# Ordered path: edge weights recomputed in PSUM each layer from stored transposed edge attributes, with pair groups of eight and new look-ahead, lag and PSUM buffer counts

A Trainium2 kernel in Tile, reviewed for correctness before it was run.

## The reference

~~~python
import numpy as np
import jax
import jax.numpy as jnp
def _softmax(x, axis=-1):
    return jax.nn.softmax(x, axis=axis)
def _gelu(x):
    return jax.nn.gelu(x, approximate=True)
def _silu(x):
    return jax.nn.silu(x)
def _sigmoid(x):
    return jax.nn.sigmoid(x)
def _layernorm(x, axis=-1, eps=1e-05):
    m = jnp.mean(x, axis=axis, keepdims=True)
    v = jnp.var(x, axis=axis, keepdims=True)
    return (x - m) / jnp.sqrt(v + eps)
def _scatter_add(tgt, idx, src, axis=0):
    return tgt.at[idx].add(src)
def _segment_sum(src, seg, n):
    return jax.ops.segment_sum(src, seg, n)
kernel_name = 'mk_gnn_resnorm_d1_gnn_r16_c835c6'
def setup_inputs(seed: int=0):
    np.random.seed(seed)
    _w = jnp.asarray
    def _rec_inputs():
        import jax
        import jax.numpy as jnp
        _gk = jax.random.key(seed)
        x = -0.0006008 + 1.001 * jax.random.normal(jax.random.fold_in(_gk, 1), (6250, 256), jnp.float32)
        src = jax.random.randint(jax.random.fold_in(_gk, 2), (100000,), 0, 6250, jnp.int32)
        dst = jnp.minimum((6250 * jax.random.uniform(jax.random.fold_in(_gk, 3), (100000,)) ** 2.0).astype(jnp.int32), 99999)
        _o = jnp.argsort(dst, stable=True)
        src = src[_o]
        dst = dst[_o]
        edge_attr_32 = 0.000398968 + 1.00027 * jax.random.normal(jax.random.fold_in(_gk, 11), (100000, 32), jnp.float32)
        edge_type_3 = jax.random.randint(jax.random.fold_in(_gk, 13), (100000,), 0, 3, jnp.int32)
        return (x, src, dst, edge_attr_32, edge_type_3)
    x, src, dst, edge_attr_32, edge_type_3 = _rec_inputs()
    def _L0_gnn_setup():
        import jax, jax.numpy as jnp
        import numpy as np
        N_NODES = 625
        N_EDGES = 10000
        D = 256
        NUM_REL = 3
        NUM_DISTS = 32
        N_LAYERS = 3
        def _gcn_forward(x, edge_index, edge_type, edge_attr, weights, roots, biases, edge_w, edge_b):
            n = x.shape[0]
            src, dst = (edge_index[0], edge_index[1])
            ew = edge_attr @ edge_w + edge_b
            rel_masks = [(edge_type == i).astype(x.dtype) for i in range(NUM_REL)]
            inv_cnt = [1.0 / jnp.maximum(jax.ops.segment_sum(m, dst, num_segments=n), 1.0) for m in rel_masks]
            for l in range(N_LAYERS):
                residual = x
                msg = jax.nn.relu(x[src] * ew)
                out = jnp.zeros((n, D), dtype=x.dtype)
                for i in range(NUM_REL):
                    h = jax.ops.segment_sum(msg * rel_masks[i][:, None], dst, num_segments=n)
                    h = h * inv_cnt[i][:, None]
                    out = out + h @ weights[l, i]
                out = out + x @ roots[l] + biases[l]
                x = residual + jax.nn.relu(out)
            return x
        key = jax.random.key(seed)
        ks = jax.random.split(key, 12)
        s = 1.0 / np.sqrt(D)
        inp = {'x': jax.random.normal(ks[0], (N_NODES, D), dtype=jnp.float32), 'edge_index': jax.random.randint(ks[1], (2, N_EDGES), 0, N_NODES, dtype=jnp.int32), 'edge_type': jax.random.randint(ks[2], (N_EDGES,), 0, NUM_REL, dtype=jnp.int32), 'edge_attr': jax.random.normal(ks[3], (N_EDGES, NUM_DISTS), dtype=jnp.float32), 'weights': jax.random.normal(ks[4], (N_LAYERS, NUM_REL, D, D), dtype=jnp.float32) * s, 'roots': jax.random.normal(ks[5], (N_LAYERS, D, D), dtype=jnp.float32) * s, 'biases': jax.random.normal(ks[6], (N_LAYERS, D), dtype=jnp.float32) * 0.01, 'edge_w': jax.random.normal(ks[7], (NUM_DISTS, D), dtype=jnp.float32) * (1.0 / np.sqrt(NUM_DISTS)), 'edge_b': jax.random.normal(ks[8], (D,), dtype=jnp.float32) * 0.01}
        return inp
    _L0_gnn_all = _L0_gnn_setup()
    _L0_gnn_in = {k: v for k, v in _L0_gnn_all.items() if k in ('weights', 'roots', 'biases', 'edge_w', 'edge_b')}
    del _L0_gnn_all
    return {'x': x, 'src': src, 'dst': dst, 'edge_attr_32': edge_attr_32, 'edge_type_3': edge_type_3, 'L0_gnn_weights': _L0_gnn_in['weights'], 'L0_gnn_roots': _L0_gnn_in['roots'], 'L0_gnn_biases': _L0_gnn_in['biases'], 'L0_gnn_edge_w': _L0_gnn_in['edge_w'], 'L0_gnn_edge_b': _L0_gnn_in['edge_b']}
def reference(x, src, dst, edge_attr_32, edge_type_3, L0_gnn_weights, L0_gnn_roots, L0_gnn_biases, L0_gnn_edge_w, L0_gnn_edge_b):
    import jax
    import jax.numpy as jnp
    def _L0_gnn_ref(x, edge_index, edge_type, edge_attr, weights, roots, biases, edge_w, edge_b):
        import jax, jax.numpy as jnp
        import numpy as np
        N_NODES = 625
        N_EDGES = 10000
        D = 256
        NUM_REL = 3
        NUM_DISTS = 32
        N_LAYERS = 3
        def _gcn_forward(x, edge_index, edge_type, edge_attr, weights, roots, biases, edge_w, edge_b):
            n = x.shape[0]
            src, dst = (edge_index[0], edge_index[1])
            ew = edge_attr @ edge_w + edge_b
            rel_masks = [(edge_type == i).astype(x.dtype) for i in range(NUM_REL)]
            inv_cnt = [1.0 / jnp.maximum(jax.ops.segment_sum(m, dst, num_segments=n), 1.0) for m in rel_masks]
            for l in range(N_LAYERS):
                residual = x
                msg = jax.nn.relu(x[src] * ew)
                out = jnp.zeros((n, D), dtype=x.dtype)
                for i in range(NUM_REL):
                    h = jax.ops.segment_sum(msg * rel_masks[i][:, None], dst, num_segments=n)
                    h = h * inv_cnt[i][:, None]
                    out = out + h @ weights[l, i]
                out = out + x @ roots[l] + biases[l]
                x = residual + jax.nn.relu(out)
            return x
        return _gcn_forward(x, edge_index, edge_type, edge_attr, weights, roots, biases, edge_w, edge_b)
    edge_index = jnp.stack([src, dst])
    x = _layernorm(x + _L0_gnn_ref(x, edge_index, edge_type_3, edge_attr_32, L0_gnn_weights, L0_gnn_roots, L0_gnn_biases, L0_gnn_edge_w, L0_gnn_edge_b), axis=-1)
    return x
_drawn_inputs = setup_inputs
def setup_inputs(seed=0):
    import zlib
    import numpy as np
    out = dict(_drawn_inputs(seed))
    spreads = {}
    factors = {'L0_gnn_biases': 8.0, 'L0_gnn_edge_b': 8.0}
    for name, (base, spread) in spreads.items():
        noise = np.random.default_rng([zlib.crc32(name.encode()), seed]).standard_normal(out[name].shape)
        drawn = base * np.exp(spread * noise) if base else spread * noise
        out[name] = jnp.asarray(drawn.astype(out[name].dtype))
    for name, factor in factors.items():
        out[name] = (out[name] * factor).astype(out[name].dtype)
    return out
~~~

## The kernel before

This version passed the check below.

Parts that the change does not touch are left out, as marked.

~~~python
from contextlib import ExitStack
import concourse.bass as bass
import concourse.tile as tile
from concourse import mybir
from concourse.masks import make_identity
from concourse._compat import with_exitstack
F32 = mybir.dt.float32
BF = mybir.dt.bfloat16
I32 = mybir.dt.int32
AF = mybir.ActivationFunctionType
ALU = mybir.AluOpType
AX = mybir.AxisListType
PSUM = bass.MemoryType.PSUM
DRAM = bass.MemoryType.DRAM
EPS = 1e-5
def split_edges(n_edges):
    for p in range(128, 0, -1):
        if n_edges % p == 0:
            return p, n_edges // p
@with_exitstack
def general_path(
    ctx: ExitStack,
# ... lines 23 to 34 left out
):
    nc = tc.nc
    P = 128
    N, D = x.shape
    E, A = edge_attr.shape
    L, R = weights.shape[:2]
    NT = (N + P - 1) // P
    NP = NT * P
    K = R * NP
    HI = K // P
    NLAST = N - (NT - 1) * P
    EP, ET = split_edges(E)
    S = P - 1
    T = 4 * ((E // S + 1 + 3) // 4)
    ROWS = T * S + 1
    A1 = A + 1
    W = A + 3
    PAD = float(K + 1)
    DC = D // P
    NB = (R + 1) * DC
    const = ctx.enter_context(tc.tile_pool(name="const", bufs=1))
    dram = ctx.enter_context(tc.tile_pool(name="dram", bufs=1, space=DRAM))
    table = dram.tile([ROWS, W], F32, name="table")
    attr_t = dram.tile([A1, T * P], F32, name="attr_t")
    sums = dram.tile([K, D], F32, name="sums")
    x_mid = [dram.tile([N, D], F32, name=f"x_mid{l}") for l in range(L - 1)]
# ... lines 61 to 63 left out
    def after_all(ins, earlier):
        for e in earlier:
            tc.add_manual_dep(ins.ins, e.ins.name, mybir.DependencyInfo(
                mybir.DependencyClass.Sync, mybir.DependencyReason.DATA))
    ident = const.tile([P, P], F32, name="ident")
    make_identity(nc, ident)
    ident_b = const.tile([P, P], BF, name="ident_b")
    nc.vector.tensor_copy(ident_b, ident)
    iota_f = const.tile([P, P], F32, name="iota_f")
    nc.gpsimd.iota(iota_f, pattern=[[1, P]], base=0, channel_multiplier=0,
                   allow_small_or_imprecise_dtypes=True)
    rel = const.tile([P, P], F32, name="rel")
    nc.gpsimd.iota(rel, pattern=[[1, P]], base=0, channel_multiplier=-1,
                   allow_small_or_imprecise_dtypes=True)
    row_f = const.tile([P, 1], F32, name="row_f")
    nc.gpsimd.iota(row_f, pattern=[[1, 1]], base=0, channel_multiplier=1,
                   allow_small_or_imprecise_dtypes=True)
    before = const.tile([P, P], F32, name="before")
    nc.vector.tensor_scalar(before, rel, 0.0, None, op0=ALU.is_gt)
    after = const.tile([P, P], F32, name="after")
    nc.vector.tensor_scalar(after, rel, 0.0, None, op0=ALU.is_lt)
    shift = const.tile([P, P], F32, name="shift")
    nc.vector.tensor_scalar(shift, rel, 1.0, None, op0=ALU.is_equal)
    ones = const.tile([P, P], F32, name="ones")
    nc.vector.memset(ones, 1.0)
    b_sb = const.tile([1, L, D], F32, name="b_sb")
    nc.scalar.dma_start(b_sb, biases[None, :, :])
    ew_sb = const.tile([A1, D], F32, name="ew_sb")
    nc.scalar.dma_start(ew_sb[:A, :], edge_w)
    nc.scalar.dma_start(ew_sb[A:A1, :], edge_b[None, :])
    x0 = const.tile([P, NT, D], F32, name="x0")
# ... lines 95 to 99 left out
    inv = const.tile([P, HI], F32, name="inv")
    src_i = const.tile([P, T], I32, name="src_i")
    seg = const.tile([P, T], F32, name="seg")
    row_i = const.tile([P, T], I32, name="row_i")
    GA = 8
    with tc.tile_pool(name="keys", bufs=1) as keys, tc.tile_pool(name="hot", bufs=3) as hot, \
            tc.tile_pool(name="hist", bufs=1, space=PSUM) as hist_p:
        zero = keys.tile([P, 2048], F32, name="zero")
# ... lines 108 to 114 left out
        pad = keys.tile([P, W], F32, name="pad")
# ... lines 116 to 121 left out
        dst_i = keys.tile([EP, ET], I32, name="dst_i")
        nc.sync.dma_start(dst_i, dst.rearrange("(p t) -> p t", p=EP))
        typ_i = keys.tile([EP, ET], I32, name="typ_i")
        nc.sync.dma_start(typ_i, edge_type.rearrange("(p t) -> p t", p=EP))
        src_e = keys.tile([EP, ET], I32, name="src_e")
        nc.sync.dma_start(src_e, src.rearrange("(p t) -> p t", p=EP))
        lo_i = keys.tile([EP, ET], I32, name="lo_i")
        nc.vector.tensor_scalar(lo_i, dst_i, P - 1, None, op0=ALU.bitwise_and)
        hi_i = keys.tile([EP, ET], I32, name="hi_i")
        nc.vector.tensor_scalar(hi_i, dst_i, 7, None, op0=ALU.arith_shift_right)
        lo = keys.tile([EP, ET], BF, name="lo")
        nc.vector.tensor_copy(lo, lo_i)
        hi = keys.tile([EP, ET], BF, name="hi")
        nc.vector.scalar_tensor_tensor(hi, typ_i, float(NT), hi_i, op0=ALU.mult, op1=ALU.add)
        meta = keys.tile([EP, ET, 3], F32, name="meta")
        nc.vector.memset(meta[:, :, 0], 1.0)
        key = keys.tile([EP, ET], F32, name="key")
# ... lines 139 to 141 left out
        iota_b = keys.tile([P, HI if HI > P else P], BF, name="iota_b")
        nc.gpsimd.iota(iota_b, pattern=[[1, iota_b.shape[1]]], base=0, channel_multiplier=0,
                       allow_small_or_imprecise_dtypes=True)
        before_b = keys.tile([P, P], BF, name="before_b")
        nc.vector.tensor_copy(before_b, before)
        def one_hots(t0, g):
            oh_lo = hot.tile([EP, GA, P], BF, name="oh_lo")
            nc.vector.tensor_tensor(oh_lo[:, :g], iota_b[:EP, None, :P].to_broadcast([EP, g, P]),
                                    lo[:, t0:t0 + g, None].to_broadcast([EP, g, P]), op=ALU.is_equal)
            oh_hi = hot.tile([EP, GA, HI], BF, name="oh_hi")
# ... lines 152 to 154 left out
        count_p = hist_p.tile([P, HI], F32, name="count_p")
# ... lines 156 to 161 left out
        count = keys.tile([P, HI], F32, name="count")
        nc.vector.tensor_copy(count, count_p)
        least1 = keys.tile([P, HI], F32, name="least1")
        nc.vector.tensor_scalar(least1, count, 1.0, None, op0=ALU.max)
        nc.vector.reciprocal(inv, least1)
        run_a = keys.tile([P, HI], F32, name="run_a")
        run_b = keys.tile([P, HI], F32, name="run_b")
# ... lines 169 to 175 left out
        first_p = hist_p.tile([P, HI], F32, name="first_p")
        nc.tensor.matmul(first_p, before, count, start=True, stop=False)
        nc.tensor.matmul(first_p, ones, cur, start=False, stop=True)
        first = keys.tile([P, HI], F32, name="first")
        nc.vector.tensor_copy(first, first_p)
        used_p = hist_p.tile([P, HI], F32, name="used_p")
        nc.tensor.matmul(used_p, ident, first, start=True, stop=False, skip_group_check=True)
        place = keys.tile([EP, ET], F32, name="place")
        puts = []
        place_i = keys.tile([EP, ET], I32, name="place_i")
        with tc.tile_pool(name="rank", bufs=3) as rank, \
                tc.tile_pool(name="rank_p", bufs=2, space=PSUM) as rank_p:
            for t0 in range(0, ET, GA):
                g = min(GA, ET - t0)
                rec = rank.tile([EP, GA, W], F32, name="rec", bufs=4)
# ... lines 191 to 194 left out
                for h0 in range(0, g, 4):
                    h = min(4, g - h0)
                    row_p = rank_p.tile([P, 4, P], F32, name="row_p")
# ... lines 198 to 201 left out
                    lo_t = rank.tile([P, 4, P], F32, name="lo_t")
                    nc.vector.tensor_scalar(lo_t[:, :h, :EP], row_p[:, :h, :EP], row_f, None,
                                            op0=ALU.is_equal)
                    same = rank.tile([EP, 4, P], BF, name="same")
# ... lines 206 to 210 left out
                    for i0 in range(0, h, 2):
                        n = min(2, h - i0)
                        at_p = rank_p.tile([EP, 2, HI], F32, name="at_p")
                        for i in range(i0, i0 + n):
                            used = rank.tile([P, HI], F32, name="used", bufs=4)
# ... lines 216 to 223 left out
                        mine = rank.tile([EP, 2, HI], F32, name="mine")
# ... lines 225 to 235 left out
    with tc.tile_pool(name="prep1", bufs=1) as prep1, tc.tile_pool(name="prep", bufs=3) as prep, \
            tc.tile_pool(name="prep_p", bufs=2, space=PSUM) as prep_p:
        key1 = prep1.tile([P, T], F32, name="key1")
        for t0 in range(0, T, GA):
            g = min(GA, T - t0)
            rec = prep.tile([P, GA, W], F32, name="rec_s")
# ... lines 242 to 246 left out
            turned = prep.tile([A1, GA, P], F32, name="turned")
            for h0 in range(0, g, 4):
                h = min(4, g - h0)
                turn_p = prep_p.tile([A1, 4, P], F32, name="turn_p")
# ... lines 251 to 255 left out
        begins = prep1.tile([P, T, 2], F32, name="begins")
        for c0 in range(0, T, 512):
            c1 = min(T, c0 + 512)
            prev_p = prep_p.tile([P, 512], F32, name="prev_p")
# ... lines 260 to 262 left out
            seg_p = prep_p.tile([P, 512], F32, name="prev_p")
# ... lines 264 to 266 left out
        nowhere = prep1.tile([P, 1], F32, name="nowhere")
        nc.vector.tensor_scalar(nowhere, row_f, PAD, None, op0=ALU.add)
        minus = prep1.tile([P, 1], F32, name="minus")
        nc.vector.tensor_scalar(minus, nowhere, 1.0, -1.0, op0=ALU.add, op1=ALU.mult)
        done = prep1.tile([P, 1], F32, name="done")
        nc.vector.tensor_scalar(done, row_f, 0.0, None, op0=ALU.is_gt)
        for c0 in range(0, T, 200):
            c1 = min(T, c0 + 200)
            to_p = prep_p.tile([P, 200, 2], F32, name="to_p")
            for t0 in range(c0, c1, 4):
                h = min(4, c1 - t0)
                oh = prep.tile([P, 4, P], F32, name="oh_seg")
# ... lines 279 to 283 left out
            to = prep.tile([P, 200, 2], F32, name="to")
            nc.vector.tensor_copy(to[:, :c1 - c0], to_p[:, :c1 - c0])
            row_s = prep.tile([P, 200], F32, name="row_s")
# ... lines 287 to 290 left out
    state = ctx.enter_context(tc.tile_pool(name="state", bufs=1))
    x_sb = state.tile([P, NT, D], F32, name="x_sb")
    edge = ctx.enter_context(tc.tile_pool(name="edge", bufs=3))
    wpool = ctx.enter_context(tc.tile_pool(name="wpool", bufs=1))
    node = ctx.enter_context(tc.tile_pool(name="node", bufs=2))
    eps = const.tile([P, 1], F32, name="eps")
    nc.vector.memset(eps, EPS)
    def edge_phase(l, x_rows, readers):
        with tc.tile_pool(name=f"edge_p{l}", bufs=3, space=PSUM) as edge_p:
            last, puts = None, []
            for t0 in range(0, T, 2):
                if t0 % GA == 0:
                    g = min(GA, T - t0)
                    at = edge.tile([A1, GA, P], F32, name="at", bufs=2)
                    nc.sync.dma_start(at[:, :g, :].rearrange("a g p -> a (g p)"),
                                      attr_t[:, t0 * P:(t0 + g) * P])
                xs = edge.tile([P, 2, D], F32, name="xs", bufs=6)
                ew_p = edge_p.tile([P, 2, D], F32, name="ew_p")
                for i in range(2):
                    t = t0 + i
                    nc.gpsimd.indirect_dma_start(
                        out=xs[:, i, :], out_offset=None, in_=x_rows[:, :],
                        in_offset=bass.IndirectOffsetOnAxis(ap=src_i[:, t:t + 1], axis=0))
                    nc.tensor.matmul(ew_p[:, i, :], at[:, t % GA, :], ew_sb, start=True, stop=True)
                oh = edge.tile([P, 2, P], F32, name="oh")
                nc.vector.tensor_tensor(oh, iota_f[:, None, :].to_broadcast([P, 2, P]),
                                        seg[:, t0:t0 + 2, None].to_broadcast([P, 2, P]), op=ALU.is_equal)
                prod = edge.tile([P, 2, D], F32, name="prod")
                nc.vector.tensor_mul(prod, ew_p, xs)
                msg = edge.tile([P, 2, D], F32, name="msg")
                nc.scalar.activation(msg, prod, AF.Relu)
                sum_p = edge_p.tile([P, 2, D], F32, name="sum_p")
                for i in range(2):
                    if last is None:
                        nc.vector.memset(msg[0:1, 0, :], 0.0)
                    else:
                        nc.vector.tensor_copy(msg[0:1, i, :], last)
                    nc.tensor.matmul(sum_p[:, i, :], oh[:, i, :], msg[:, i, :], start=True, stop=True)
                    last = sum_p[0:1, i, :]
                res = edge.tile([P, 2, D], F32, name="res", bufs=4)
                nc.scalar.activation(res, sum_p, AF.Copy)
                for i in range(2):
                    put = nc.gpsimd.indirect_dma_start(
# ... lines 334 to 338 left out
                    puts.append(put)
        return puts
    def load_weights(l):
        w_sb = wpool.tile([P, NB, D], F32, name="w_sb")
        nc.scalar.dma_start(w_sb[:, :R * DC, :], weights[l].rearrange("r (c p) e -> p (r c) e", p=P))
        nc.scalar.dma_start(w_sb[:, R * DC:, :], roots[l].rearrange("(c p) e -> p c e", p=P))
        return w_sb
    def node_phase(l, w_sb, x_in, x_out, puts):
        loads = []
        rows = sums.rearrange("(r c p) d -> c p r d", r=R, p=P)
        with tc.tile_pool(name=f"node_p{l}", bufs=2, space=PSUM) as node_p:
            for c in range(NT):
                n = P if c < NT - 1 else NLAST
                h = node.tile([P, R, D], F32, name="h", bufs=3)
                loads.append(nc.sync.dma_start(h, rows[c]))
                after_all(loads[-1], puts)
                hs = node.tile([P, R, D], F32, name="hs")
                nc.vector.tensor_mul(hs, h, inv[:, c::NT, None].to_broadcast([P, R, D]))
                t_p = node_p.tile([P, NB, P], F32, name="t_p")
                for k in range(NB):
                    r, d = divmod(k, DC)
                    block = hs[:, r, d * P:(d + 1) * P] if r < R else x_in[:, c, d * P:(d + 1) * P]
                    nc.tensor.transpose(t_p[:, k, :], block, ident)
                t_s = node.tile([P, NB, P], F32, name="t_s")
                nc.scalar.activation(t_s[:, :NB // 2], t_p[:, :NB // 2], AF.Copy)
                nc.vector.tensor_copy(t_s[:, NB // 2:], t_p[:, NB // 2:])
                o_p = node_p.tile([P, D], F32, name="o_p")
                for k in range(NB):
                    nc.tensor.matmul(o_p, t_s[:, k, :], w_sb[:, k, :], start=(k == 0), stop=False)
                nc.tensor.matmul(o_p, ones[0:1, :], b_sb[:, l, :], start=False, stop=True)
                nc.vector.scalar_tensor_tensor(x_sb[:, c, :], o_p, 0.0, x_in[:, c, :],
                                               op0=ALU.max, op1=ALU.add)
                if x_out is not None:
                    nc.scalar.dma_start(x_out[c * P:c * P + n, :], x_sb[:n, c, :])
                    continue
                y = node.tile([P, D], F32, name="y")
                nc.vector.tensor_add(y, x_sb[:, c, :], x0[:, c, :])
                stats = node.tile([P, nc.vector.BN_STATS_DIM], F32, name="stats")
                nc.vector.bn_stats(stats, y)
                mv = node.tile([P, nc.vector.BN_AGGR_DIM], F32, name="mv")
                nc.vector.bn_aggr(mv, stats)
                std = node.tile([P, 1], F32, name="std")
                nc.scalar.activation(std, mv[:, 1:2], AF.Sqrt, bias=eps)
                rstd = node.tile([P, 1], F32, name="rstd")
                nc.vector.reciprocal(rstd, std)
                o_s = node.tile([P, D], F32, name="o_s", bufs=3)
                nc.vector.tensor_scalar(o_s, y, mv[:, 0:1], rstd, op0=ALU.subtract, op1=ALU.mult)
                nc.sync.dma_start(out[c * P:c * P + n, :], o_s[:n, :])
        return loads
    readers = zeroed
    for l in range(L):
        w_sb = load_weights(l)
        puts = edge_phase(l, x if l == 0 else x_mid[l - 1], readers)
        readers = node_phase(l, w_sb, x0 if l == 0 else x_sb, x_mid[l] if l < L - 1 else None, puts)
@with_exitstack
def ordered_path(ctx, tc, x, edge_attr, weights, roots, biases, edge_w, edge_b, out, src_i, seg, place_i, consts):
    nc = tc.nc
    P = 128
    N, D = x.shape
    E, A = edge_attr.shape
    L, R = weights.shape[:2]
    NT = (N + P - 1) // P
    T = (E + P - 1) // P
    T -= T % -2
    U = T // 2
    A1 = A + 1
    DC = D // P
    UP = P // 2
    AR = UP + A1
    WK = R * WIN
    AHEAD = 8
    order, _, moved, least, most = schedule(N, E, 1)
    reach = []
    for u, (lo, hi) in enumerate(zip(least, most)):
        if u < order[0]:
            reach.append((ASIDE + lo, ASIDE + hi))
        elif lo // RING == hi // RING:
            reach.append((lo % RING, hi % RING))
        else:
            reach.append((0, RING - 1))
    ident, ones, iota_w = consts
    dram = ctx.enter_context(tc.tile_pool(name="dram_o", bufs=1, space=DRAM))
    ew_all = dram.tile([(U + 3) // 4, P, 8 * D], F32, name="ew_all")
    x_mid = [dram.tile([N, D], F32, name=f"x_mid{l}") for l in range(L - 1)]
    big = ctx.enter_context(tc.tile_pool(name="big", bufs=1))
    ew_sb = big.tile([P, D], F32, name="ew_sb")
    for row in (0, UP):
        nc.scalar.dma_start(ew_sb[row:row + A, :], edge_w)
        nc.scalar.dma_start(ew_sb[row + A:row + A1, :], edge_b[None, :])
    x_all = big.tile([P, NT, D], F32, name="x_all")
    x_root = big.tile([P, ROOTS, D], F32, name="x_root")
    acc = big.tile([P, DC + 1, R, ASIDE + 2 * P + WIN], F32, name="acc")
    inv = big.tile([P, NT, R], F32, name="inv")
    zero = big.tile([P, 1], F32, name="zero_o")
    nc.vector.memset(zero, 0.0)
    eps = big.tile([P, 1], F32, name="eps")
    nc.vector.memset(eps, EPS)
    full_ones = big.tile([P, P], BF, name="full_ones")
    nc.vector.memset(full_ones, 1.0)
    ans = [big.tile([P, 4, 2, UP], F32, name=f"an{i}") for i in range(3)]
    for an in ans:
        nc.vector.memset(an, 0.0)
        nc.vector.memset(an[:, :, :, A:A1], 1.0)
    for c in range(DC):
        nc.vector.memset(acc[:, c], 0.0)
    nc.scalar.activation(acc[:, DC].rearrange("p r n -> p (r n)"),
                         zero.to_broadcast([P, R * (ASIDE + 2 * P + WIN)]), AF.Copy)
    nc.vector.memset(x_all[:, NT - 1, :], 0.0)
    edge = ctx.enter_context(tc.tile_pool(name="edge", bufs=2))
    wpool = ctx.enter_context(tc.tile_pool(name="wpool", bufs=1))
    o_pool = ctx.enter_context(tc.tile_pool(name="o_p", bufs=1, space=PSUM))
    r_pool = ctx.enter_context(tc.tile_pool(name="r_p", bufs=1, space=PSUM))
    groups = list(dict.fromkeys(u // 4 for u in order))
    def first_of(p, n):
        return p == 0 or order[p - 1] // n != order[p] // n
    def last_of(p, n):
        return p == U - 1 or order[p + 1] // n != order[p] // n
    def load_attrs(g):
        an = ans[groups.index(g) % 3]
        t0 = 8 * g
        full = min(8, E // P - t0)
        if full > 0:
            nc.sync.dma_start(an.rearrange("p k i a -> p (k i) a")[:, :full, :A],
                              edge_attr[t0 * P:(t0 + full) * P, :].rearrange("(g p) a -> p g a", p=P))
        if 0 <= full < 8 and (t0 + full) * P < E:
            nc.sync.dma_start(an.rearrange("p k i a -> p (k i) a")[:E - (t0 + full) * P, full, :A],
                              edge_attr[(t0 + full) * P:, :])
    def load_x(c0):
        n = min(6, NT - 1 - c0)
        if n > 0:
            nc.scalar.dma_start(x_all[:, c0:c0 + n, :], x[c0 * P:(c0 + n) * P, :].rearrange("(c p) d -> p c d", p=P))
# ... lines 470 to 472 left out
    def load_root(l):
        r_sb = wpool.tile([P, DC, D], F32, name="r_sb")
        nc.sync.dma_start(r_sb, roots[l].rearrange("(c p) e -> p c e", p=P))
        b_sb = wpool.tile([P, D], F32, name="b_sb")
        nc.sync.dma_start(b_sb, biases[l:l + 1, :].to_broadcast([P, D]))
        return r_sb, b_sb
    def load_ew(l, g):
        ew = edge.tile([P, 4, 2, D], F32, name="ew_s", bufs=3)
        if l > 0:
            n = min(4, U - 4 * g)
            nc.sync.dma_start(ew[:, :n].rearrange("p k i d -> p (k i d)"), ew_all[g, :, :n * 2 * D])
        return ew
    def layer(l, r_sb, b_sb, ews, pools):
        h_pool = pools.enter_context(tc.tile_pool(name="h_p", bufs=2 if l == 0 else 5, space=PSUM))
        if l == 0:
            ew_pool = pools.enter_context(tc.tile_pool(name="ew_p", bufs=1, space=PSUM))
            t_pool = pools.enter_context(tc.tile_pool(name="turn_p", bufs=1, space=PSUM))
        LAG = 1 if l == 0 else 3
        starts = schedule(N, E, LAG)[1]
        moved = schedule(N, E, LAG)[2]
        x_rows = x if l == 0 else x_mid[l - 1]
        w_sb = wpool.tile([P, R * DC, D], F32, name="w_sb")
        CH = DC + 1 if l == 0 else DC
        xs, ew_ps, ats, ohs, h_ps, turns, o_ps, rs = {}, {}, {}, {}, {}, {}, {}, {}
        x0s, mvs, oh_bs, t_ss, places = {}, {}, {}, {}, []
        r_next, ews_next = (None, None), {}
        def gather(u):
            xs[u] = edge.tile([P, 2, D], F32, name="xs", bufs=16)
            for i in range(2):
                t = 2 * u + i
                nc.gpsimd.indirect_dma_start(
                    out=xs[u][:, i, :], out_offset=None, in_=x_rows[:, :],
                    in_offset=bass.IndirectOffsetOnAxis(ap=src_i[:, t:t + 1], axis=0))
        def store_ew(g):
            n = min(4, U - 4 * g)
            nc.sync.dma_start(ew_all[g, :, :n * 2 * D], ews[g][:, :n].rearrange("p k i d -> p (k i d)"))
        def pairs_of(q):
            return range(min(2, U - 2 * q))
        def turn(q):
            turns[q] = t_pool.tile([P, 2, P], F32, name="turn_p")
            for k in pairs_of(q):
                nc.tensor.transpose(turns[q][:, k, :], ans[groups.index(q // 2) % 3][:, q % 2 * 2 + k].rearrange("p i a -> p (i a)"),
                                    ident)
        def keep_attrs(q):
            n = len(pairs_of(q))
            ats[q] = edge.tile([AR, 2, P], F32, name="at", bufs=1)
            nc.scalar.activation(ats[q][:, :n], turns[q][:AR, :n, :], AF.Copy)
        def make_ew(q):
            ew_ps[q] = ew_pool.tile([P, 2, 2, D], F32, name="ew_p")
            for k in pairs_of(q):
                for i in range(2):
                    nc.tensor.matmul(ew_ps[q][:, i, k, :], ats[q][i * UP:i * UP + A1, k, :],
                                     ew_sb[i * UP:i * UP + A1, :], start=True, stop=True)
        def keep_ew(q):
            if q // 2 not in ews:
                ews[q // 2] = load_ew(0, q // 2)
            for k in pairs_of(q):
                nc.scalar.activation(ews[q // 2][:, q % 2 * 2 + k], ew_ps[q][:, :, k, :], AF.Copy)
        def weigh(u):
            nc.vector.tensor_mul(xs[u], ews[u // 4][:, u % 4], xs[u])
        def bound(u):
            nc.scalar.activation(xs[u], xs[u], AF.Relu)
        def one_hot(u):
            ohs[u] = edge.tile([P, 2, WK], F32, name="oh", bufs=6)
            nc.vector.tensor_tensor(ohs[u], iota_w[:, None, :].to_broadcast([P, 2, WK]),
                                    seg[:, 2 * u:2 * u + 2, None].to_broadcast([P, 2, WK]), op=ALU.is_equal)
            if l == 0:
                oh_bs[u] = edge.tile([P, 2, WK], BF, name="oh_b", bufs=6)
                nc.scalar.activation(oh_bs[u], ohs[u], AF.Copy)
        def reduce(u):
            h_ps[u] = h_pool.tile([P, DC + 1, WK], F32, name="h_p")
            for d in range(CH):
                for i in range(2):
                    nc.tensor.matmul(h_ps[u][:, d, :], xs[u][:, i, d * P:(d + 1) * P] if d < DC else full_ones,
                                     (ohs if d < DC else oh_bs)[u][:, i, :], start=(i == 0), stop=(i == 1))
        def add(u):
            if places[:1] != [u // 8]:
                u0 = u // 8 * 8
                k = min(4, -(-(U - u0) // 2))
                _, packed = nc.values_load_multi_w_load_instructions(
                    place_i[0:1, u0 // 2:u0 // 2 + k], engines=[mybir.EngineType.DVE], min_val=0, max_val=PACK * PACK - 1,
                    skip_runtime_bounds_check_because="each half is a place in acc")
                places[:] = [u // 8]
                for v in packed:
                    places.extend([v & (PACK - 1), v >> PACK.bit_length() - 1])
            place = nc.s_assert_within(places[1 + u % 8], *reach[u],
                                       skip_runtime_bounds_check_because="it is a place in acc")
            there = acc[:, :CH, :, bass.ds(place, WIN)]
            nc.vector.tensor_tensor(there, h_ps[u][:, :CH].rearrange("p c (r w) -> p c r w", r=R), there, op=ALU.add)
        def root_turn(c):
            rs[c] = r_pool.tile([P, 2, DC * P], F32, name="r_p")
            for d in range(DC):
                nc.tensor.transpose(rs[c][:, 0, d * P:(d + 1) * P], x_all[:, c, d * P:(d + 1) * P], ident)
        def root_turned(c):
            t_ss[c] = edge.tile([P, DC, P], F32, name="t_s", bufs=1)
            nc.scalar.activation(t_ss[c], rs[c][:, 0, :], AF.Copy)
        def root_mul(c):
            for d in range(DC):
                nc.tensor.matmul(rs[c][:, 1, :], t_ss[c][:, d, :], r_sb[:, d, :], start=(d == 0), stop=(d == DC - 1))
        def root_keep(c):
            nc.vector.tensor_add(x_root[:, at_root[c], :], rs[c][:, 1, :], b_sb)
            if l == L - 1:
                nc.vector.tensor_add(x_all[:, c, :], x_all[:, c, :], x0s[c])
        def node_mul(c, part):
            n = min(P, N - c * P)
            slot = slot_of(c)
            if part == 0:
                o_ps[c] = o_pool.tile([P, 4, D], F32, name="o_p")
            o_p = o_ps[c]
            for r in ((0, 1), (2,))[part]:
                for d in range(DC):
                    nc.tensor.matmul(o_p[:n, r, :], acc[:, d, r, slot:slot + n], w_sb[:, r * DC + d, :],
                                     start=(d == 0), stop=(d == DC - 1))
            if l == 0 and part == 1:
                for r in range(R):
                    nc.tensor.transpose(o_p[:n, 3, r:r + 1], acc[0:1, DC, r, slot:slot + n], ident[0:1, 0:1])
        def slot_of(c):
            return c % (RING // P) * P if c > 1 else ASIDE + c * P
        def move():
            there = acc[:, :CH, :, ASIDE + P:ASIDE + 2 * P]
# ... lines 593 to 595 left out
        def clear(slot):
            nc.scalar.activation(acc[:, :CH, :, slot:slot + P],
                                 zero[:, :, None, None].to_broadcast([P, CH, R, P]), AF.Copy)
            if slot == 0:
                nc.scalar.activation(acc[:, :CH, :, RING:ASIDE], zero[:, :, None, None].to_broadcast([P, CH, R, WIN]),
                                     AF.Copy)
        def node_end(c):
            n = min(P, N - c * P)
            o_p = o_ps[c]
            if l == 0:
                nc.vector.tensor_scalar(inv[:n, c, :], o_p[:n, 3, :R], 1.0, None, op0=ALU.max)
# ... lines 607 to 611 left out
            if l < L - 1:
                nc.sync.dma_start(x_mid[l][c * P:c * P + n, :], x_all[:n, c, :])
                return
            stats = edge.tile([P, nc.vector.BN_STATS_DIM], F32, name="stats")
            nc.vector.bn_stats(stats[:n], x_all[:n, c, :])
            mv = mvs[c] = edge.tile([P, nc.vector.BN_AGGR_DIM + 1], F32, name="mv")
            nc.vector.bn_aggr(mv[:n, :nc.vector.BN_AGGR_DIM], stats[:n])
            nc.scalar.activation(mv[:n, 2:3], mv[:n, 1:2], AF.Sqrt, bias=eps[:n])
        def norm(c):
            n = min(P, N - c * P)
            mv = mvs[c]
            nc.vector.reciprocal(mv[:n, 1:2], mv[:n, 2:3])
            nc.vector.tensor_scalar(x_all[:n, c, :], x_all[:n, c, :], mv[:n, 0:1], mv[:n, 1:2],
                                    op0=ALU.subtract, op1=ALU.mult)
            nc.sync.dma_start(out[c * P:c * P + n, :], x_all[:n, c, :])
        def load_x0(c):
            n = min(P, N - c * P)
            x0s[c] = edge.tile([P, D], F32, name="x0", bufs=2)
            if n < P:
                nc.vector.memset(x0s[c], 0.0)
            nc.sync.dma_start(x0s[c][:n, :], x[c * P:c * P + n, :])
        node_at = {s: c for c, s in enumerate(starts)}
        turns_of = [node_at[s] for s in sorted(node_at)]
# ... lines 635 to 643 left out
        for it in range(-9, max(starts) + 6):
            def pair(k):
                return order[it + k] if 0 <= it + k < U else None
            if pair(AHEAD) is not None:
                gather(pair(AHEAD))
            if l == 0 and pair(9) is not None and first_of(it + 9, 4):
                load_attrs(pair(9) // 4)
            if l > 0 and pair(AHEAD) is not None and pair(AHEAD) // 4 not in ews:
                ews[pair(AHEAD) // 4] = load_ew(l, pair(AHEAD) // 4)
            if l == 0 and it >= -4 and (it + 4) % 20 == 0 and (it + 4) // 20 * 6 < NT - 1:
                load_x((it + 4) // 20 * 6)
            if it == 10:
                nc.sync.dma_start(w_sb, weights[l].rearrange("r (c p) e -> p (r c) e", p=P))
            if l == L - 1 and it + 2 in root_at:
                load_x0(root_at[it + 2])
            if l < L - 1 and it == U - 10:
                r_next = load_root(l + 1)
            if l < L - 1 and U <= it < U + 2:
                ews_next[groups[it - U]] = load_ew(l + 1, groups[it - U])
            if pair(0) is not None:
                reduce(pair(0))
            if pair(3) is not None:
                weigh(pair(3))
                bound(pair(3))
            if pair(-LAG) is not None:
                add(pair(-LAG))
            if l == 0:
                for k, work in ((4, keep_ew), (5, make_ew), (6, keep_attrs), (7, turn)):
                    if pair(k) is not None and first_of(it + k, 2):
                        work(pair(k) // 2)
                if pair(3) is not None and last_of(it + 3, 4):
                    store_ew(pair(3) // 4)
            if it in root_at:
                root_turn(root_at[it])
            if it - 1 in root_at:
# ... lines 679 to 685 left out
            if it - 2 == moved:
                clear(P)
            if it + 1 in node_at and slot_of(node_at[it + 1]) == 0:
                wrap()
            if it in node_at:
# ... lines 691 to 693 left out
            if it - 3 in node_at:
                node_end(node_at[it - 3])
                clear(slot_of(node_at[it - 3]))
            if it - 4 in node_at and l == L - 1:
                norm(node_at[it - 4])
            if pair(3) is not None:
                one_hot(pair(3))
        return (*r_next, ews_next)
    with tc.manual_schedule():
        state = (*load_root(0), {})
        for l in range(L):
            with ExitStack() as pools:
                state = layer(l, *state, pools)
WIN = 40
RING = 1024
ASIDE = RING + WIN
ROOTS = 16
PACK = 2048
def schedule(N, E, lag):
    P = 128
    U = -(-E // (2 * P))
    NT = -(-N // P)
    done = []
    for c in range(NT):
        edges = E * min(1.0, (P * (c + 1) / N) ** 0.5)
        done.append(U if c == NT - 1 else min(U, -(-int(edges) // (2 * P)) + 4))
    K = -(-done[0] // 4) * 4
    order = list(range(K, U)) + list(range(K - 1, -1, -1))
    moved = done[1] - K + lag
    starts = [0] * NT
    step = moved
    for c in range(2, NT):
        step = starts[c] = max(done[c] - K + lag + 1, step + 4)
    whole = U - int(0.55 * K)
    starts[1] = max(whole + lag, step + 4)
    starts[0] = max(U + lag - 1, starts[1] + 4)
    node = lambda e: int(N * min(1.0, max(0.0, e / E)) ** 2)
    least = [node(2 * P * u - 1024) for u in range(U)]
    most = [node(2 * P * u + 1024) for u in range(U)]
    for p, u in enumerate(order, lag):
        if u >= K:
            assert all(p <= starts[c] or least[u] >= P * (c + 1) for c in range(2, NT))
            assert p <= moved or least[u] >= 2 * P
            assert all(p < starts[c] or least[u] >= P * c for c in range(8, NT, 8))
            for b in range(RING // P + 1, (most[u] + WIN - 1) // P + 1):
                assert (moved + 2 if b - RING // P == 1 else starts[b - RING // P] + 3) < p
        else:
            assert most[u] <= 2 * P and (p <= starts[1] or most[u] + WIN <= P)
    return order, starts, moved, least, most
@with_exitstack
def kernel_body(ctx, tc, x, src, dst, edge_attr, edge_type, weights, roots, biases, edge_w,
                            edge_b, out):
    nc = tc.nc
    P = 128
    N, D = x.shape
    E = src.shape[0]
    NT = (N + P - 1) // P
    J = 7
    Q = -(-E // (P * J))
    TC = Q * J
    T = (E + P - 1) // P
    T -= T % -2
    U = T // 2
    WK = 3 * WIN
    K = schedule(N, E, 1)[0][0]
    keep = ctx.enter_context(tc.tile_pool(name="keep", bufs=1))
    ident = keep.tile([P, P], F32, name="ident_o")
    make_identity(nc, ident)
    ones = keep.tile([1, P], F32, name="ones_o")
    nc.vector.memset(ones, 1.0)
    iota_w = keep.tile([P, WK], F32, name="iota_w")
    nc.gpsimd.iota(iota_w, pattern=[[1, WK]], base=0, channel_multiplier=0,
                   allow_small_or_imprecise_dtypes=True)
    src_i = keep.tile([P, TC], I32, name="src_io")
    seg = keep.tile([P, TC], F32, name="seg_o")
    place_i = keep.tile([1, (U + 1) // 2], I32, name="place_i")
    flag = keep.tile([1, 1], I32, name="flag")
    with tc.tile_pool(name="look", bufs=1) as look, tc.tile_pool(name="look_p", bufs=2, space=PSUM) as look_p:
        def by_tile(ap, pad, name, queue):
            full, rest = divmod(E, P * J)
            raw = look.tile([Q, P * J], I32, name=name + "_raw")
# ... lines 775 to 778 left out
            raw_f = look.tile([Q, J, P], F32, name=name + "_rf")
            nc.vector.tensor_copy(raw_f.rearrange("q j p -> q (j p)"), raw)
            turned = look.tile([P, Q, J], F32, name=name + "_t")
            for j0 in range(0, J, 4):
                h = min(4, J - j0)
                turn = look_p.tile([P, 4, Q], F32, name="turn")
                for j in range(h):
                    nc.tensor.transpose(turn[:, j, :], raw_f[:, j0 + j, :], ident[:Q, :Q])
                nc.scalar.activation(turned.rearrange("p q j -> p j q")[:, j0:j0 + h, :], turn[:, :h, :], AF.Copy)
            return turned.rearrange("p q j -> p (q j)")
        src_t = by_tile(src, 0, "src", nc.sync)
        dst_t = by_tile(dst, 0, "dst", nc.scalar)
        typ_t = by_tile(edge_type, 1000, "typ", nc.sync)
        base = look.tile([1, U], F32, name="base")
        nc.vector.tensor_scalar(base, dst_t[0:1, 0:2 * U:2], float(N - 1), 0.0, op0=ALU.min, op1=ALU.max)
        _, _, _, least_at, most_at = schedule(N, E, 1)
        limits = look.tile([1, 2, U], F32, name="limits")
        for k, ats in enumerate((least_at, most_at)):
            u0 = 0
            for u in range(1, U + 1):
                if u == U or ats[u] != ats[u0]:
                    nc.gpsimd.memset(limits[:, k, u0:u], float(ats[u0]))
                    u0 = u
        nc.vector.tensor_sub(limits[:, 0, :], limits[:, 0, :], base)
        nc.vector.tensor_sub(limits[:, 1, :], base, limits[:, 1, :])
        astray = look.tile([1, 1], F32, name="astray")
        nc.vector.tensor_reduce(astray, limits, AX.XY, ALU.max)
        base_p = look_p.tile([P, 512], F32, name="base_p")
        nc.tensor.matmul(base_p[:, :U], ones, base, start=True, stop=True)
        off = look.tile([P, TC], F32, name="off")
        nc.vector.tensor_tensor(off[:, :2 * U].rearrange("p (u i) -> p u i", i=2),
                                dst_t[:, :2 * U].rearrange("p (u i) -> p u i", i=2),
                                base_p[:, :U, None].to_broadcast([P, U, 2]), op=ALU.subtract)
        ends = look.tile([P, 4], F32, name="ends")
# ... lines 813 to 820 left out
        beyond = look.tile([P, 1], F32, name="beyond")
# ... lines 822 to 824 left out
        beyond_p = look_p.tile([1, P], F32, name="beyond_p", bufs=1)
        nc.tensor.transpose(beyond_p, beyond, ident)
        worst = look.tile([1, 1], F32, name="worst")
# ... lines 828 to 831 left out
        base_i = look.tile([1, U + 1], I32, name="base_i")
        nc.vector.memset(base_i, 0)
        nc.vector.tensor_copy(base_i[:, :U], base)
        ring_i = look.tile([1, U + 1], I32, name="ring_i")
        nc.vector.tensor_scalar(ring_i, base_i, RING - 1, None, op0=ALU.bitwise_and)
        ring = look.tile([1, U + 1], F32, name="ring")
        nc.vector.tensor_copy(ring, ring_i)
        nc.vector.tensor_scalar(ring[:, :K], base[:, :K], float(ASIDE), None, op0=ALU.add)
        place = look.tile([1, (U + 1) // 2], F32, name="place")
# ... lines 841 to 850 left out
_INS = ['x', 'src', 'dst', 'edge_attr_32', 'edge_type_3', 'L0_gnn_weights', 'L0_gnn_roots',
        'L0_gnn_biases', 'L0_gnn_edge_w', 'L0_gnn_edge_b']
def kernel(**inputs):
# ... lines 854 to 860 left out
    for name in _INS:
        a = _np.ascontiguousarray(inputs[name])
        arrays[f"in_{name}_dram"] = a
        args.append(nc.dram_tensor(f"in_{name}_dram", a.shape, _mybir.dt.from_np(a.dtype),
                                   kind="ExternalInput").ap())
    shape = tuple(inputs["x"].shape)
    args.append(nc.dram_tensor("out_0_dram", shape, _mybir.dt.float32, kind="ExternalOutput").ap())
# ... lines 868 to 872 left out
~~~

## The change

The earlier version computed the edge weights once in layer 0, kept them in DRAM as `ew_all` and streamed them back in later layers. This version stores the smaller transposed attributes in `at_all`. Every layer rebuilds the weights with a matmul into PSUM, and the message product reads them from there. This removes the ScalarE copy of the weights and cuts the streamed bytes per pair of edge tiles from 2·D to P floats per partition. Groups grow to eight pairs, K is rounded to that group, and the later layers give two `h_p` banks to `ew_p` and shorten LAG to 2.

~~~diff
--- before.py
+++ after.py
@@ -403,11 +403,10 @@
     U = T // 2
     A1 = A + 1
     DC = D // P
     UP = P // 2
-    AR = UP + A1
     WK = R * WIN
-    AHEAD = 8
+    AHEAD = 9
     order, _, moved, least, most = schedule(N, E, 1)
     reach = []
     for u, (lo, hi) in enumerate(zip(least, most)):
         if u < order[0]:
@@ -417,9 +416,9 @@
         else:
             reach.append((0, RING - 1))
     ident, ones, iota_w = consts
     dram = ctx.enter_context(tc.tile_pool(name="dram_o", bufs=1, space=DRAM))
-    ew_all = dram.tile([(U + 3) // 4, P, 8 * D], F32, name="ew_all")
+    at_all = dram.tile([(U + GROUP - 1) // GROUP, P, GROUP * P], F32, name="at_all")
     x_mid = [dram.tile([N, D], F32, name=f"x_mid{l}") for l in range(L - 1)]
     big = ctx.enter_context(tc.tile_pool(name="big", bufs=1))
     ew_sb = big.tile([P, D], F32, name="ew_sb")
     for row in (0, UP):
@@ -448,8 +447,9 @@
     wpool = ctx.enter_context(tc.tile_pool(name="wpool", bufs=1))
     o_pool = ctx.enter_context(tc.tile_pool(name="o_p", bufs=1, space=PSUM))
     r_pool = ctx.enter_context(tc.tile_pool(name="r_p", bufs=1, space=PSUM))
     groups = list(dict.fromkeys(u // 4 for u in order))
+    at_groups = list(dict.fromkeys(u // GROUP for u in order))
     def first_of(p, n):
         return p == 0 or order[p - 1] // n != order[p] // n
     def last_of(p, n):
         return p == U - 1 or order[p + 1] // n != order[p] // n
@@ -475,38 +475,38 @@
         nc.sync.dma_start(r_sb, roots[l].rearrange("(c p) e -> p c e", p=P))
         b_sb = wpool.tile([P, D], F32, name="b_sb")
         nc.sync.dma_start(b_sb, biases[l:l + 1, :].to_broadcast([P, D]))
         return r_sb, b_sb
-    def load_ew(l, g):
-        ew = edge.tile([P, 4, 2, D], F32, name="ew_s", bufs=3)
+    def pairs_in(g):
+        return min(GROUP, U - GROUP * g)
+    def load_at(l, g):
+        at = edge.tile([P, GROUP, P], F32, name="at", bufs=3)
         if l > 0:
-            n = min(4, U - 4 * g)
-            nc.sync.dma_start(ew[:, :n].rearrange("p k i d -> p (k i d)"), ew_all[g, :, :n * 2 * D])
-        return ew
-    def layer(l, r_sb, b_sb, ews, pools):
-        h_pool = pools.enter_context(tc.tile_pool(name="h_p", bufs=2 if l == 0 else 5, space=PSUM))
+            nc.sync.dma_start(at[:, :pairs_in(g)].rearrange("p k e -> p (k e)"), at_all[g, :, :pairs_in(g) * P])
+        return at
+    def layer(l, r_sb, b_sb, ats, pools):
+        h_pool = pools.enter_context(tc.tile_pool(name="h_p", bufs=2 if l == 0 else 3, space=PSUM))
+        ew_pool = pools.enter_context(tc.tile_pool(name="ew_p", bufs=1, space=PSUM))
         if l == 0:
-            ew_pool = pools.enter_context(tc.tile_pool(name="ew_p", bufs=1, space=PSUM))
             t_pool = pools.enter_context(tc.tile_pool(name="turn_p", bufs=1, space=PSUM))
-        LAG = 1 if l == 0 else 3
+        LAG = 1 if l == 0 else 2
         starts = schedule(N, E, LAG)[1]
         moved = schedule(N, E, LAG)[2]
         x_rows = x if l == 0 else x_mid[l - 1]
         w_sb = wpool.tile([P, R * DC, D], F32, name="w_sb")
         CH = DC + 1 if l == 0 else DC
-        xs, ew_ps, ats, ohs, h_ps, turns, o_ps, rs = {}, {}, {}, {}, {}, {}, {}, {}
+        xs, ew_ps, ohs, h_ps, turns, o_ps, rs = {}, {}, {}, {}, {}, {}, {}
         x0s, mvs, oh_bs, t_ss, places = {}, {}, {}, {}, []
-        r_next, ews_next = (None, None), {}
+        r_next, ats_next = (None, None), {}
         def gather(u):
             xs[u] = edge.tile([P, 2, D], F32, name="xs", bufs=16)
             for i in range(2):
                 t = 2 * u + i
                 nc.gpsimd.indirect_dma_start(
                     out=xs[u][:, i, :], out_offset=None, in_=x_rows[:, :],
                     in_offset=bass.IndirectOffsetOnAxis(ap=src_i[:, t:t + 1], axis=0))
-        def store_ew(g):
-            n = min(4, U - 4 * g)
-            nc.sync.dma_start(ew_all[g, :, :n * 2 * D], ews[g][:, :n].rearrange("p k i d -> p (k i d)"))
+        def store_at(g):
+            nc.sync.dma_start(at_all[g, :, :pairs_in(g) * P], ats[g][:, :pairs_in(g)].rearrange("p k e -> p (k e)"))
         def pairs_of(q):
             return range(min(2, U - 2 * q))
         def turn(q):
             turns[q] = t_pool.tile([P, 2, P], F32, name="turn_p")
@@ -514,23 +514,21 @@
                 nc.tensor.transpose(turns[q][:, k, :], ans[groups.index(q // 2) % 3][:, q % 2 * 2 + k].rearrange("p i a -> p (i a)"),
                                     ident)
         def keep_attrs(q):
             n = len(pairs_of(q))
-            ats[q] = edge.tile([AR, 2, P], F32, name="at", bufs=1)
-            nc.scalar.activation(ats[q][:, :n], turns[q][:AR, :n, :], AF.Copy)
+            g = 2 * q // GROUP
+            if g not in ats:
+                ats[g] = load_at(0, g)
+            nc.scalar.activation(ats[g][:, 2 * q % GROUP:2 * q % GROUP + n], turns[q][:, :n, :], AF.Copy)
         def make_ew(q):
             ew_ps[q] = ew_pool.tile([P, 2, 2, D], F32, name="ew_p")
             for k in pairs_of(q):
                 for i in range(2):
-                    nc.tensor.matmul(ew_ps[q][:, i, k, :], ats[q][i * UP:i * UP + A1, k, :],
+                    nc.tensor.matmul(ew_ps[q][:, i, k, :],
+                                     ats[2 * q // GROUP][i * UP:i * UP + A1, (2 * q + k) % GROUP, :],
                                      ew_sb[i * UP:i * UP + A1, :], start=True, stop=True)
-        def keep_ew(q):
-            if q // 2 not in ews:
-                ews[q // 2] = load_ew(0, q // 2)
-            for k in pairs_of(q):
-                nc.scalar.activation(ews[q // 2][:, q % 2 * 2 + k], ew_ps[q][:, :, k, :], AF.Copy)
         def weigh(u):
-            nc.vector.tensor_mul(xs[u], ews[u // 4][:, u % 4], xs[u])
+            nc.vector.tensor_mul(xs[u], ew_ps[u // 2][:, :, u % 2, :], xs[u])
         def bound(u):
             nc.scalar.activation(xs[u], xs[u], AF.Relu)
         def one_hot(u):
             ohs[u] = edge.tile([P, 2, WK], F32, name="oh", bufs=6)
@@ -647,10 +645,10 @@
             if pair(AHEAD) is not None:
                 gather(pair(AHEAD))
             if l == 0 and pair(9) is not None and first_of(it + 9, 4):
                 load_attrs(pair(9) // 4)
-            if l > 0 and pair(AHEAD) is not None and pair(AHEAD) // 4 not in ews:
-                ews[pair(AHEAD) // 4] = load_ew(l, pair(AHEAD) // 4)
+            if l > 0 and pair(AHEAD) is not None and pair(AHEAD) // GROUP not in ats:
+                ats[pair(AHEAD) // GROUP] = load_at(l, pair(AHEAD) // GROUP)
             if l == 0 and it >= -4 and (it + 4) % 20 == 0 and (it + 4) // 20 * 6 < NT - 1:
                 load_x((it + 4) // 20 * 6)
             if it == 10:
                 nc.sync.dma_start(w_sb, weights[l].rearrange("r (c p) e -> p (r c) e", p=P))
@@ -658,22 +656,26 @@
                 load_x0(root_at[it + 2])
             if l < L - 1 and it == U - 10:
                 r_next = load_root(l + 1)
             if l < L - 1 and U <= it < U + 2:
-                ews_next[groups[it - U]] = load_ew(l + 1, groups[it - U])
+                ats_next[at_groups[it - U]] = load_at(l + 1, at_groups[it - U])
+            two = [order[p] for p in range(it + 3, min(it + 5, U)) if order[p] // 2 == pair(3) // 2] if (
+                pair(3) is not None and first_of(it + 3, 2)) else []
+            if two:
+                make_ew(two[0] // 2)
             if pair(0) is not None:
                 reduce(pair(0))
-            if pair(3) is not None:
-                weigh(pair(3))
-                bound(pair(3))
             if pair(-LAG) is not None:
                 add(pair(-LAG))
+            for u in two:
+                weigh(u)
+                bound(u)
             if l == 0:
-                for k, work in ((4, keep_ew), (5, make_ew), (6, keep_attrs), (7, turn)):
+                for k, work in ((5, keep_attrs), (6, turn)):
                     if pair(k) is not None and first_of(it + k, 2):
                         work(pair(k) // 2)
-                if pair(3) is not None and last_of(it + 3, 4):
-                    store_ew(pair(3) // 4)
+                if pair(3) is not None and last_of(it + 3, GROUP):
+                    store_at(pair(3) // GROUP)
             if it in root_at:
                 root_turn(root_at[it])
             if it - 1 in root_at:
                 root_turned(root_at[it - 1])
@@ -697,9 +699,9 @@
             if it - 4 in node_at and l == L - 1:
                 norm(node_at[it - 4])
             if pair(3) is not None:
                 one_hot(pair(3))
-        return (*r_next, ews_next)
+        return (*r_next, ats_next)
     with tc.manual_schedule():
         state = (*load_root(0), {})
         for l in range(L):
             with ExitStack() as pools:
@@ -707,8 +709,9 @@
 WIN = 40
 RING = 1024
 ASIDE = RING + WIN
 ROOTS = 16
+GROUP = 8
 PACK = 2048
 def schedule(N, E, lag):
     P = 128
     U = -(-E // (2 * P))
@@ -716,9 +719,9 @@
     done = []
     for c in range(NT):
         edges = E * min(1.0, (P * (c + 1) / N) ** 0.5)
         done.append(U if c == NT - 1 else min(U, -(-int(edges) // (2 * P)) + 4))
-    K = -(-done[0] // 4) * 4
+    K = -(-done[0] // GROUP) * GROUP
     order = list(range(K, U)) + list(range(K - 1, -1, -1))
     moved = done[1] - K + lag
     starts = [0] * NT
     step = moved
~~~

## The check

The check is the build for the chip, then a run in the instruction-level simulator with its race detector on. The run must end, and the outputs must be finite and agree with the reference within bounds. The ways it can end:

A. it passes
B. a data race: two accesses to the same memory (SBUF, PSUM or DRAM) that nothing orders, a PSUM bank conflict among them
C. a semaphore race: a wait that different increments can meet, or an increment or clear that is not ordered with a wait and can change what the wait sees
D. deadlock or hang: instructions wait on each other for ever, whether the build finds the cycle, the simulator stops, or the run times out
E. NaN or inf turns up in an output or on the way
F. wrong values: finite, but they differ from the reference by more than the check allows
G. a read of memory that was never written or still holds another tile's data, or an access out of bounds
H. the build refuses the kernel: no space, an operand or instruction that the hardware rules do not allow, or a check of the builder such as low-precision accumulation
I. the chip stops the program with an error

## The review, before the run

Sizes used below: E=100000, N=6250, U=391, NT=49. `done[0]`=60, so K moves from 60 to 64. The order is 64..390, then 63..0.

**PSUM space.** `o_p` takes 2 banks and `r_p` takes 1. `ew_p` is [P,2,2,256] fp32, which is 4096 B or 2 banks. Layer 0 adds `h_p` 2 and `turn_p` 1, giving 8. Later layers add `h_p` 3, giving 8. This fits exactly.

**`ew_p`, one buffer.**
- PE writes it in `make_ew(two[0] // 2)`. VectorE reads it in `weigh(u)` for both members of `two`, in the same iteration. Every reader therefore precedes the next `make_ew` in program order, so the slot wait cannot form a cycle.
- Each index `i` fills one 2 KiB bank. The k=1 `start=True` clears the bits of that bank but not the k=0 data, as the Trainium skill's PSUM page states. No group is left accumulating.
- The product has one PSUM input and one SBUF input.

**Pairing.** `two` starts only where `first_of(it + 3, 2)` holds. The pairs are 64/65 up to 388/389, then 390 alone, then 63/62 down to 1/0. For q=195, `pairs_of` gives k=0 only and `weigh(390)` reads `u % 2`=0. In the reversed half the index is still `u % 2`, so weights and gathered rows match.

**Back-to-back q=195 and q=31.** `turn(195)` is at it=320. `keep_attrs(195)` at it=321 comes before `turn(31)` in the same iteration. `make_ew` follows at 323 and 324. The single `turn_p` buffer holds.

**`at`, three buffers.**
- In layer 0 a full group of eight is live from p_first−5 to p_last−3. In later layers it is live from p_first−9 to about p_first+3. At most two groups overlap.
- The preload at it=U and U+1 brings groups 8 and 9, and the loop runs to at least U+5. Group 10 then takes the third slot, after the old layer's last group has finished.

**Unwritten bytes.**
- `keep_attrs` now copies all 128 partitions of `turns`. The transpose input is `(i a)` = 128 columns of `ans`, which is fully memset, so all are written.
- Group 48 holds 7 pairs. `pairs_in` limits both the store and the load to 7, and index 7 is never read.
- `at_all` has 49 groups. K=64 is a multiple of 8, so no group straddles the turn of the order.

**Store before load.** `store_at` runs at p_last−3, after the group's last `keep_attrs` at p_last−5 or earlier. Loads start only at it=U. The DRAM tile is tracked in the same way `ew_all` was.

**`h_p` and LAG.** `reduce(it)` precedes `add(it-2)`, so three tiles are live with three buffers. The slot for `it` was freed by `add(it-3)` one iteration earlier. The last add in later layers is at 392, and `starts[0]`=U+lag−1=392. The add stands before the node work in the loop body.

**`xs` and `oh`.** A gather at p−9 reuses the slot reduced at p−16. The loop begins at −9, so position 0 is gathered. The one-hots still fit in six buffers.

**Schedule asserts.**
- For u≥K, both p and `starts[c]` (c≥2) contain −K+lag, so the conditions do not change and cover fewer u.
- For u<K, `most[63]`=183≤256. `starts[1]`=356+lag, so u≥34 arrive in time. `most[33]`+WIN=96≤128.
- `least[64]`=147, so the first phase never touches node block 0.
- `kernel_body` takes the same K for the `ASIDE` offset, and places stay below PACK.

**Numerics.** The same fp32 matmul runs on the same operands, so the edge weights should be unchanged.

**Space in SBUF.** `at` costs 12 KiB per partition and replaces 24 KiB of `ew_s` plus the old `at`.

**Least trusted.** The `root_at` / `at_root` construction is not shown. Node starts now come 4 iterations earlier in layer 0 and 5 in later layers, while `load_x` keeps absolute times. The first node starts at 39 in layer 0, when 18 blocks of x have been loaded, so ample slack is likely.

Chances: A 89%, B 2%, C 1%, D 2%, E 1%, F 2%, G 1%, H 2%, I 0%.

Forecast: A

## The result

The version passed the check. It also gave the right result on a Trainium2 chip.

## An earlier try

An earlier version of this change read memory that it had not written, or went out of bounds:

~~~text
RuntimeError: Attempt to read data for sbuf tensor at_1058 (id: 52) accessed memory that's partially uninitialized
~~~

From that version to this one:

~~~diff
--- before.py
+++ after.py
@@ -714,19 +714,19 @@
 PACK = 2048
 def schedule(N, E, lag):
     P = 128
     U = -(-E // (2 * P))
     NT = -(-N // P)
     done = []
     for c in range(NT):
         edges = E * min(1.0, (P * (c + 1) / N) ** 0.5)
         done.append(U if c == NT - 1 else min(U, -(-int(edges) // (2 * P)) + 4))
-    K = -(-done[0] // 4) * 4
+    K = -(-done[0] // GROUP) * GROUP
     order = list(range(K, U)) + list(range(K - 1, -1, -1))
     moved = done[1] - K + lag
     starts = [0] * NT
     step = moved
     for c in range(2, NT):
         step = starts[c] = max(done[c] - K + lag + 1, step + 4)
     whole = U - int(0.55 * K)
     starts[1] = max(whole + lag, step + 4)
     starts[0] = max(U + lag - 1, starts[1] + 4)
~~~

## Why

**Groups of eight and the turn of the order.** The earlier try decides this place. Its only difference is `K = -(-done[0] // 4) * 4`, and it stopped on a partially uninitialised read of an `at` tile.

- With `done[0]`=60 the old line gives K=60. The order is then 60..390 followed by 59..0, and group 7 (pairs 56..63) is split across the two runs.
- Positions 0..3 are pairs 60..63, and position 4 is pair 64 of group 8. So `last_of(it + 3, GROUP)` holds at it=0 and calls `store_at(7)`.
- `pairs_in(7)` is 8, so the store reads `ats[g][:, :pairs_in(g)]` whole. `keep_attrs` had written only indices 4..7; pairs 56..59 come at positions 331..334. Indices 0..3 were unwritten.
- The message names the tile but not the instruction. The store fits, because the other reader, `make_ew`, takes only indices already written.

The new line `K = -(-done[0] // GROUP) * GROUP` gives K=64. Groups 8..48 then lie in the rising run and groups 7..0 in the falling run, each visited once without a break.

`if g not in ats` would have kept the old tile for the second visit.

**The short last group.** Group 48 holds pairs 384..390, which is seven. `return min(GROUP, U - GROUP * g)` limits both the store and the load. A plain `GROUP` there would read index 7, which nothing writes (not run).

**All partitions of `at`.** The store reads 128 partitions. `keep_attrs` now copies `turns[q][:, :n, :]`, and the transposed `ans` block has 128 columns, filled by `nc.vector.memset(an, 0.0)`. With the old cut at `AR`=97, rows 97..127 would be stored unwritten (not run).

**`ew_p` with one buffer.** In each trip where `two` is not empty, `make_ew(two[0] // 2)` comes first and `weigh(u)` for every member of `two` follows in the same trip. All readers of one tile therefore precede the next `make_ew` in code order, and no slot wait turns back on itself. Index `i` takes a whole 2 KiB bank. Each output is one matmul with `start=True, stop=True`, so no open partial sum can lose its bits.

**`h_p` with three buffers.** `reduce(it)` stands before `add(it-2)`, so three tiles are live at once. The slot it needs was held by position it−3, and `add` freed that slot in the previous trip. Keeping LAG at 3 with three buffers would put that `add` after the `reduce` in the same trip, so the slot would be wanted before its release (not run).

**PSUM total.** `o_p` 2, `r_p` 1, `ew_p` 2, with `h_p` 2 and `turn_p` 1 in layer 0, or `h_p` 3 later. Both sums are 8 banks, with none spare.

**Look-ahead.** With `AHEAD = 9` and a loop that begins at −9, position 0 is gathered in the first trip. The preload at it=391 and 392 follows the last `make_ew` (it=386) and the last `store_at` (it=387).

**Not settled.** The construction of `root_at` is left out above, so its agreement with the earlier node starts rests on the pass and the chip result alone. The pass covers one set of sizes. Nothing shown measures speed.

## On a chip

Here the chip question has an answer for one case: this version also gave the right result on a Trainium2 chip. In general a simulator pass is not a chip run, though the check's race detector does look for PSUM bank conflicts, which by the Trainium skill's PSUM page the hardware does not arbitrate and reports as a collision; how many chip runs were made, and under what load, is not shown.

## The review in hindsight

The forecast was right. The step that counted was "K=64 is a multiple of 8, so no group straddles the turn of the order". The earlier try shows that this is the line on which the change stood or fell. The review gave it one sentence under unwritten bytes, without spelling out what K=60 would do to `store_at`, and named `root_at` as least trusted instead.

One statement is loose. "Node starts now come 4 iterations earlier in layer 0 and 5 in later layers" holds for blocks 2 and up. `starts[1]` depends on `int(0.55 * K)`, which goes from 33 to 35, so it moves by 2 in layer 0. `starts[0]` is `U + lag - 1` and does not move there. The review's own figures 356+lag and 392 were correct, so no conclusion changes.

## What to carry to other kernels

When a group or block size changes, find every constant that was rounded to the old size, above all the points where a visiting order jumps or reverses. A group split by such a point can be closed and stored before all its members are written, and by the account above the earlier try here stopped on just that kind of read. Check the last, short group in the same pass, for the store and the load alike.
